# A change to a kernel

A Trainium2 kernel in raw Bass. Each change is traced through the code before it is run; then its result is given, and at the end why.

## The inputs

From the reference program:

~~~python
kernel_name = 'mk_sandwich_d1_jaxref_r8_29bc3e'
~~~

The reference program's inputs, by name, type and shape:

~~~text
L0_attn_hidden_states: float32 [2, 1024, 512]
L0_attn_w_in: float32 [1284, 512]
L0_attn_conv_w: float32 [768, 4]
L0_attn_conv_b: float32 [768]
L0_attn_A_log: float32 [4]
L0_attn_D: float32 [4]
L0_attn_dt_bias: float32 [4]
L0_attn_w_out: float32 [512, 512]
L0_attn_ln1_w: float32 [512]
L0_attn_ln2_w: float32 [512]
L0_attn_gate_w: float32 [1792, 512]
L0_attn_up_w: float32 [1792, 512]
L0_attn_down_w: float32 [512, 1792]
L0_ffn_lora_A: float32 [8, 16, 512]
L0_ffn_lora_B: float32 [8, 512, 16]
L0_ffn_W: float32 [512, 512]
L0_ffn_bias: float32 [512]
L0_ffn_lora_weights: float32 [8]
~~~

## The kernel

This version passes the check below. Parts that the changes do not touch are left out, as marked.

~~~python
from contextlib import ExitStack
import concourse.bass as bass
from concourse import mybir
F32 = mybir.dt.float32
F32R = mybir.dt.float32r
ALU = mybir.AluOpType
ACT = mybir.ActivationFunctionType
P = 128
EPS = 1e-5
BATCH, SEQ, D_MODEL = 2, 1024, 512
HEADS, STATE, TAPS = 4, 128, 4
D_INNER = 512
# ... lines 13 to 16 left out
KD = D_MODEL // P
TILES = 4
BT = TILES * P
# ... lines 20 to 24 left out
CONV = 2 + HEADS
IN_GROUPS = [("dt", 2 * D_INNER + 2 * P, 0)] + \
# ... lines 27 to 29 left out
NG = len(IN_GROUPS)
IN_AT = [[9, 10], [0, 1, 2], [3, 4, 5], [6, 7, 8]]
# ... lines 32 to 35 left out
        self.sem = ctx.enter_context(nc.semaphore(name))
        self.per = per
        self.base = SEED if seeded else 0
    def at(self, block, n=None):
        return (block + self.base) * self.per + (self.per if n is None else n)
# ... lines 41 to 50 left out
def state_space_phase(nc, x, w_in, w_out, conv_w, conv_b, a_log, d_skip, dt_bias, ln1, h_scratch):
    with ExitStack() as ctx:
        def sb(name, shape, dt=F32):
            return ctx.enter_context(nc.sbuf_tensor(name, shape, dt))
# ... lines 55 to 60 left out
        wdt = sb("wdt", [P, KD, 2 * HEADS], F32R)
        wo_hi, wo_lo = sb("wo_hi", [P, HEADS, D_MODEL], F32R), sb("wo_lo", [P, HEADS, D_MODEL], F32R)
        xin = sb("xin", [P, TILES, D_MODEL])
        zt_hi, zt_lo = sb("zt_hi", [P, KD, BT], F32R), sb("zt_lo", [P, KD, BT], F32R)
# ... lines 65 to 86 left out
        y32 = sb("y32", [P, HEADS, P])
        y_hi, y_lo = sb("y_hi", [P, HEADS, P], F32R), sb("y_lo", [P, HEADS, P], F32R)
        ident, upper = sb("ident", [P, P]), sb("upper", [P, P])
        after_f, ones_f = xb32[:, 0, :], xb32[:, 1, :]
        after, ones = sb("after", [P, P], F32R), sb("ones", [P, P], F32R)
        ln1_sb, cw_sb, cb_sb = sb("ln1_sb", [P, KD]), sb("cw_sb", [P, CONV, TAPS]), sb("cb_sb", [P, CONV])
        head_sb = sb("head_sb", [P, 3, HEADS])
        neg_a = sb("neg_a", [P, HEADS])
        mhalf = sb("mhalf", [P, TILES])
        bn = sb("bn", [P, TILES, 6])
        mv = sb("mv", [P, TILES, 2])
        lt = sb("lt", [P, 8, TILES])
# ... lines 99 to 105 stand in the diff
        p_in = [psum("p_in0"), psum("p_in1")]
        p_tr, p_d, p_s, p_y, p_st, p_o = (psum(n) for n in ("p_tr", "p_d", "p_s", "p_y", "p_st", "p_o"))
        ln1_in, par_in, wout_in = (sig(n, 1, False) for n in ("ln1_in", "par_in", "wout_in"))
        win_in = [sig(f"win_in{k}", 1, False) for k in range(KD)]
        x_in = sig("x_in", 32, False)
        xr_in = [sig(f"xr_in{u}", 16, False) for u in range(TILES)]
# ... lines 112 to 117 left out
        dve = {n: sig(n, per) for n, per in dict(
            bn_made=TILES, mean_var=TILES, normed=TILES, zt_lo_made=TILES, tap=4 * CONV, hist=1,
            dt_abs=1, dt_step=14, dt_tail=4, dt_ready=1, xb_copied=4, xb_lo_made=4, wd_made=4, xs_made=4,
            t1=4, t2=4, att_made=4, s_lo_made=4, s_updated=4, y_gated=4, y_lo_made=4, xhat=4, h_made=4).items()}
        act = {n: sig(n, per) for n, per in dict(
            zt_hi_made=TILES, in_out=NG, silu_made=CONV, dt_exp=1, dec_made=4, ecs_made=4, c_hi_made=4, b_hi_made=4,
            xb_hi_made=4, att_hi_made=4, cp_hi_made=4, xs_hi_made=4, s_hi_made=4, y_hi_made=4).items()}
        pool = {n: sig(n, per) for n, per in dict(
# ... lines 126 to 135 stand in the diff
            return cxs(i, 2 * BT, HEADS * BT).rearrange("p (h t) -> p h t", h=HEADS)[:, :, u * P:(u + 1) * P]
        def z_of(i, u):
            v = zs[:, bass.ds((i % 2) * ZS, ZS)]
            return v.rearrange("p (h t) -> p h t", h=HEADS)[:, :, u * P:(u + 1) * P]
        def per_head(v):
            return v.rearrange("p (h o) -> p h o", o=1).broadcast_to([P, HEADS, P])
# ... lines 142 to 147 left out
        def _(sp):
            def load_x(i):
                for b in range(BATCH):
                    src = x_blocks[b, bass.ds(i, 1)].rearrange("o p c d -> (o p) c d")
                    sp.dma_start(xin[:, b * CPB:(b + 1) * CPB, :], src).then_inc(x_in.sem, 16)
# ... lines 153 to 176 left out
            def body(i, first, more):
                if more:
                    sp.wait_ge(s["zt_ps"].sem, s["zt_ps"].at(i))
                    load_x(i + 1)
                if not first:
                    for q in range(1, TILES):
                        store_and_load(i - 1, q)
                if more:
# ... lines 185 to 193 left out
            sp.wait_ge(h_out.sem, h_out.at(BLOCKS - 1))
        @block.tensor
        def _(t):
            for v in pe.values():
                v.seed(t)
            def turn(j):
# ... lines 200 to 210 stand in the diff
                    kind, col, _ = IN_GROUPS[g]
                    if g == 0:
                        t.wait_ge(s["zt_lo_made"].sem, s["zt_lo_made"].at(j))
# ... lines 214 to 227 stand in the diff
                            for l, r in split_passes(wi_hi, wi_lo, zt_hi, zt_lo):
                                ins = nc.tensor.matmul(bank[:, :], l[:, k, col:col + P], r[:, k, :],
# ... lines 230 to 235 stand in the diff
                nc.tensor.matmul(p_d[:, :], after[:, :], flat(r_hi[:, :, :]), start=True, stop=False)
                nc.tensor.matmul(p_d[:, :], after[:, :], flat(r_lo[:, :, :]), start=False, stop=True).then_inc(s["d_ps"].sem, 1)
                t.wait_ge(s["xb_copied"].sem, s["xb_copied"].at(i, q + 1))
                t.wait_ge(s["xs_made"].sem, s["xs_made"].at(i, q))
                for n in range(2):
                    ins = nc.tensor.transpose(p_tr[:, n * P:(n + 1) * P], xb32[:, n, :], ident[:, :])
                ins.then_inc(s["tr_ps"].sem, 1)
                t.wait_ge(s["c_hi_made"].sem, s["c_hi_made"].at(i, q + 1))
                t.wait_ge(s["c_lo_made"].sem, s["c_lo_made"].at(i, q + 1))
                t.wait_ge(s["b_hi_made"].sem, s["b_hi_made"].at(i, q + 1))
                t.wait_ge(s["b_lo_made"].sem, s["b_lo_made"].at(i, q + 1))
                t.wait_ge(s["t2"].sem, s["t2"].at(i, q))
                for n, (l, r) in enumerate(split_passes(b_hi, b_lo, c_hi, c_lo)):
                    ins = nc.tensor.matmul(p_s[:, :], l[:, :], flat(r[:, :, :]), start=(n == 0), stop=(n == 2))
                ins.then_inc(s["sc_ps"].sem, 1)
                t.wait_ge(s["dec_made"].sem, s["dec_made"].at(i, q + 1))
                nc.tensor.matmul(p_d[:, :], ones[:, :], flat(r_hi[:, :, :]), start=True, stop=False)
                nc.tensor.matmul(p_d[:, :], ones[:, :], flat(r_lo[:, :, :]), start=False, stop=True).then_inc(s["cs_ps"].sem, 1)
            def back(i, q):
                t.wait_ge(s["xs_hi_made"].sem, s["xs_hi_made"].at(i, q + 1))
                t.wait_ge(s["xs_lo_made"].sem, s["xs_lo_made"].at(i, q + 1))
                t.wait_ge(s["s_updated"].sem, s["s_updated"].at(i, q))
                for n, (l, r) in enumerate(split_passes(xb_hi, xb_lo, xs_hi, xs_lo)):
                    ins = nc.tensor.matmul(p_st[:, :], l[:, q % 2, 1, :], flat(r[:, :, :]), start=(n == 0), stop=(n == 2))
                ins.then_inc(s["st_ps"].sem, 1)
                t.wait_ge(s["att_hi_made"].sem, s["att_hi_made"].at(i, q + 1))
                t.wait_ge(s["att_lo_made"].sem, s["att_lo_made"].at(i, q + 1))
                t.wait_ge(s["y_gated"].sem, s["y_gated"].at(i, q))
                for n, (l, r) in enumerate(split_passes(xb_hi, xb_lo, att_hi, att_lo)):
                    nc.tensor.matmul(p_y[:, :], l[:, q % 2, 0, :], flat(r[:, q % 2, :, :]), start=(n == 0), stop=False,
                                     skip_group_check=True)
                t.wait_ge(s["cp_hi_made"].sem, s["cp_hi_made"].at(i, q + 1))
                t.wait_ge(s["cp_lo_made"].sem, s["cp_lo_made"].at(i, q + 1))
                t.wait_ge(s["s_hi_made"].sem, s["s_hi_made"].at(i, q + 1))
                t.wait_ge(s["s_lo_made"].sem, s["s_lo_made"].at(i, q + 1))
                for h in range(HEADS):
                    for n, (l, r) in enumerate(split_passes(s_hi, s_lo, cp_hi, cp_lo)):
                        ins = nc.tensor.matmul(p_y[:, h * P:(h + 1) * P], l[:, q % 2, h, :], r[:, q % 2, h, :], start=False,
                                               stop=(h == HEADS - 1 and n == 2), skip_group_check=True)
                ins.then_inc(s["y_ps"].sem, 1)
            def output(i, q):
                t.wait_ge(wo_lo_made.sem, wo_lo_made.at(0, 1))
                t.wait_ge(s["y_hi_made"].sem, s["y_hi_made"].at(i, q + 1))
                t.wait_ge(s["y_lo_made"].sem, s["y_lo_made"].at(i, q + 1))
                t.wait_ge(s["h_made"].sem, s["h_made"].at(i, q))
                n = 0
                for h in range(HEADS):
                    for l, r in split_passes(y_hi, y_lo, wo_hi, wo_lo):
                        ins = nc.tensor.matmul(p_o[:, :], l[:, h, :], r[:, h, :], start=(n == 0), stop=(n == 3 * HEADS - 1))
                        n += 1
                ins.then_inc(s["o_ps"].sem, 1)
            def body(i, first, more):
                if not first:
                    front(i - 1, 3)
                    back(i - 1, 2)
                    project(i, IN_AT[3])
                    output(i - 1, 2)
                project(i, IN_AT[0][:1])
                if not first:
# ... lines 295 to 306 stand in the diff
                output(i, 0)
                front(i, 2)
                back(i, 1)
                if more:
                    project(i + 1, IN_AT[2])
                output(i, 1)
            t.wait_ge(consts.sem, consts.at(0, 5))
# ... lines 314 to 320 stand in the diff
            body(BLOCKS - 1, False, False)
            front(BLOCKS - 1, 3)
            back(BLOCKS - 1, 2)
            output(BLOCKS - 1, 2)
            back(BLOCKS - 1, 3)
            output(BLOCKS - 1, 3)
        @block.scalar
        def _(a):
            for v in act.values():
                v.seed(a)
            def turn(j):
                for u in range(TILES):
                    a.wait_ge(s["zt_ps"].sem, s["zt_ps"].at(j, u + 1))
# ... lines 334 to 347 stand in the diff
                    else:
                        ins = nc.scalar.activation(zs[:, bass.ds((j % 2) * ZS + n * BT, BT)], p_in[g % 2][:, :], ACT.Silu)
                    ins.then_inc(s["in_out"].sem, 1)
            def dt_exp(j):
                a.wait_ge(s["dt_abs"].sem, s["dt_abs"].at(j))
                nc.scalar.activation(dtt[:, 2, :], dtt[:, 1, :], ACT.Exp, scale=-1.0).then_inc(s["dt_exp"].sem, 1)
            def silu(j, first, count):
                a.wait_ge(s["tap"].sem, s["tap"].at(j, TAPS * (first + count)))
                part = cxs(j, first * BT, count * BT)
                nc.scalar.activation(part, part, ACT.Silu).then_inc(s["silu_made"].sem, count)
            def prepare_b(i, q):
                a.wait_ge(s["sc_ps"].sem, s["sc_ps"].at(i, q))
                a.wait_ge(s["xb_copied"].sem, s["xb_copied"].at(i, q + 1))
                nc.scalar.copy(b_hi[:, :], xb32[:, 1, :]).then_inc(s["b_hi_made"].sem, 1)
            def prepare_c(i, q):
                if q == 0:
                    a.wait_ge(s["silu_made"].sem, s["silu_made"].at(i))
                nc.scalar.copy(c_hi[:, :, :], c_of(i, ORDER[q])).then_inc(s["c_hi_made"].sem, 1)
# ... lines 366 to 368 left out
            def front(i, q):
                b = ORDER[q] // CPB
                a.wait_ge(s["y_ps"].sem, s["y_ps"].at(i, q - 1))
                a.wait_ge(s["s_updated"].sem, s["s_updated"].at(i, q - 1))
                nc.scalar.copy(flat(s_hi[:, q % 2, :, :]), flat(state[:, b, :, :])).then_inc(s["s_hi_made"].sem, 1)
                a.wait_ge(s["d_ps"].sem, s["d_ps"].at(i, q + 1))
                a.wait_ge(s["t1"].sem, s["t1"].at(i, q))
                nc.scalar.activation(flat(dec[:, :, :]), p_d[:, :], ACT.Exp).then_inc(s["dec_made"].sem, 1)
                a.wait_ge(s["tr_ps"].sem, s["tr_ps"].at(i, q + 1))
                nc.scalar.copy(xb_hi[:, q % 2, :, :].rearrange("p n t -> p (n t)"), p_tr[:, 0:2 * P]).then_inc(s["xb_hi_made"].sem, 1)
                a.wait_ge(s["cs_ps"].sem, s["cs_ps"].at(i, q + 1))
                a.wait_ge(s["s_decayed"].sem, s["s_decayed"].at(i, q))
                nc.scalar.activation(flat(ecs[:, :, :]), p_d[:, :], ACT.Exp).then_inc(s["ecs_made"].sem, 1)
            def halves(i, q):
                a.wait_ge(s["xs_made"].sem, s["xs_made"].at(i, q + 1))
                a.wait_ge(s["st_ps"].sem, s["st_ps"].at(i, q))
                nc.scalar.copy(flat(xs_hi[:, :, :]), flat(xs32[:, :, :])).then_inc(s["xs_hi_made"].sem, 1)
                a.wait_ge(s["cp_made"].sem, s["cp_made"].at(i, q + 1))
                nc.scalar.copy(flat(cp_hi[:, q % 2, :, :]), flat(cp32[:, :, :])).then_inc(s["cp_hi_made"].sem, 1)
                a.wait_ge(s["att_made"].sem, s["att_made"].at(i, q + 1))
                nc.scalar.copy(flat(att_hi[:, q % 2, :, :]), flat(att32[:, :, :])).then_inc(s["att_hi_made"].sem, 1)
            def back(i, q):
                a.wait_ge(s["y_gated"].sem, s["y_gated"].at(i, q + 1))
                a.wait_ge(s["o_ps"].sem, s["o_ps"].at(i, q))
                nc.scalar.copy(flat(y_hi[:, :, :]), flat(y32[:, :, :])).then_inc(s["y_hi_made"].sem, 1)
# ... lines 394 to 399 left out
            def body(i, first, more):
                if not first:
                    front(i - 1, 3)
                    halves(i - 1, 3)
                    evacuate(i, IN_AT[3][:1])
                    back(i - 1, 2)
# ... lines 406 to 424 stand in the diff
                    evacuate(i + 1, IN_AT[1][1:])
                front(i, 2)
                halves(i, 2)
                if more:
                    evacuate(i + 1, IN_AT[2][:1])
                back(i, 1)
                prepare(i, 3)
                if more:
                    evacuate(i + 1, IN_AT[2][1:])
            wv = cx[:, 0:KD * D_PROJ].rearrange("p (k n) -> p k n", k=KD)
            def split_w(k):
                a.wait_ge(win_scaled.sem, win_scaled.at(0, k + 1))
                nc.scalar.copy(wi_hi[:, k, :], wv[:, k, 0:NW])
                nc.scalar.copy(wdt[:, k, 0:HEADS], wv[:, k, NW:D_PROJ]).then_inc(wi_hi_made.sem, 1)
            for k in range(KD):
                split_w(k)
            turn(0)
            a.wait_ge(par_in.sem, par_in.at(0, 5 * 16))
            nc.scalar.activation(neg_a[:, :], head_sb[:, 0, :], ACT.Exp).then_inc(neg_a_made.sem, 1)
            evacuate(0, IN_AT[1][:1])
            dt_exp(0)
            evacuate(0, IN_AT[1][1:])
            evacuate(0, IN_AT[2])
            a.wait_ge(wout_in.sem, wout_in.at(0, 16))
            nc.scalar.copy(flat(wo_hi[:, :, :]), zs[:, ZS:ZS + HEADS * D_MODEL]).then_inc(wo_hi_made.sem, 1)
            evacuate(0, IN_AT[3])
# ... lines 451 to 456 left out
            front(last, 3)
            halves(last, 3)
            back(last, 2)
            back(last, 3)
        @block.gpsimd
        def _(g):
            for v in pool.values():
                v.seed(g)
            nc.gpsimd.memset(ident[:, :], 0.0).then_inc(mask_made.sem, 1)
# ... lines 466 to 470 left out
            nc.gpsimd.affine_select(out=ident[:, :], in_=ident[:, :], compare_op=ALU.not_equal, fill=1.0, base=0,
# ... lines 472 to 479 left out
            def norm_scales(j):
# ... lines 481 to 484 left out
                ve, rstd, t1, t2, t3, r1, m1, m2 = (lt[:, n, :] for n in range(8))
# ... lines 486 to 493 left out
                do(nc.gpsimd.tensor_scalar(ve, var, EPS, 1.0, ALU.add, ALU.mult))
# ... lines 495 to 500 left out
                do(nc.gpsimd.tensor_tensor(t2, t1, rstd, ALU.mult))
                do(nc.gpsimd.tensor_scalar(m2, m1, -1.0, 1.0, ALU.mult, ALU.mult))
                after_all()
                do(nc.gpsimd.tensor_scalar(t3, t2, EPS, 1.0, ALU.add, ALU.mult))
# ... lines 505 to 511 left out
            def prepare(i, q):
# ... lines 513 to 516 left out
                g.wait_ge(s["cs_ps"].sem, s["cs_ps"].at(i, q))
# ... lines 518 to 530 left out
            def front(i, q):
                u = ORDER[q]
                g.wait_ge(s["ecs_made"].sem, s["ecs_made"].at(i, q + 1))
                g.wait_ge(s["cp_hi_made"].sem, s["cp_hi_made"].at(i, q))
                waits_apart(g, passed_pool)
                nc.gpsimd.tensor_tensor(cp32[:, :, :], c_of(i, u), ecs[:, :, :], ALU.mult).then_inc(s["cp_made"].sem, 1)
                g.wait_ge(s["xs_hi_made"].sem, s["xs_hi_made"].at(i, q + 1))
                nc.gpsimd.tensor_tensor(flat(xs_lo[:, :, :]), flat(xs32[:, :, :]), flat(xs_hi[:, :, :].bitcast(F32)),
                                        ALU.subtract).then_inc(s["xs_lo_made"].sem, 1)
                g.wait_ge(s["cp_hi_made"].sem, s["cp_hi_made"].at(i, q + 1))
                nc.gpsimd.tensor_tensor(flat(cp_lo[:, q % 2, :, :]), flat(cp32[:, :, :]),
                                        flat(cp_hi[:, q % 2, :, :].bitcast(F32)), ALU.subtract).then_inc(s["cp_lo_made"].sem, 1)
                g.wait_ge(s["att_hi_made"].sem, s["att_hi_made"].at(i, q + 1))
                nc.gpsimd.tensor_tensor(flat(att_lo[:, q % 2, :, :]), flat(att32[:, :, :]),
                                        flat(att_hi[:, q % 2, :, :].bitcast(F32)), ALU.subtract).then_inc(s["att_lo_made"].sem, 1)
                g.wait_ge(s["s_lo_made"].sem, s["s_lo_made"].at(i, q + 1))
                decay = ecs[:, :, P - 1:P].broadcast_to([P, HEADS, P])
                nc.gpsimd.tensor_tensor(state[:, u // CPB, :, :], state[:, u // CPB, :, :], decay, ALU.mult)\
                    .then_inc(s["s_decayed"].sem, 1)
            def body(i, first, more):
                if not first:
                    front(i - 1, 3)
                    prepare(i, 0)
                if more:
                    norm_scales(i + 1)
                front(i, 0)
                prepare(i, 1)
                front(i, 1)
                prepare(i, 2)
                front(i, 2)
# ... lines 561 to 576 left out
            front(BLOCKS - 1, 3)
        @block.vector
        def _(v):
            for e in dve.values():
                e.seed(v)
            def stats(j):
                v.wait_ge(x_in.sem, x_in.at(j))
                v.wait_ge(s["ln_scale"].sem, s["ln_scale"].at(j - 1))
                for u in range(TILES):
                    nc.vector.bn_stats(bn[:, u, :], xin[:, u, :]).then_inc(s["bn_made"].sem, 1)
# ... lines 587 to 590 left out
            def normalise(j):
                v.wait_ge(s["ln_scale"].sem, s["ln_scale"].at(j))
                for u in range(TILES):
                    nc.vector.tensor_scalar(xin[:, u, :], xin[:, u, :], lz[:, 0, u:u + 1], lz[:, 1, u:u + 1],
                                            ALU.mult, ALU.add).then_inc(s["normed"].sem, 1)
            def turn(j):
# ... lines 597 to 603 stand in the diff
                    n = IN_GROUPS[g][2]
                    acc = cxs(j, n * BT, BT).rearrange("p (b t) -> p b t", b=BATCH)
                    v.wait_ge(s["in_out"].sem, s["in_out"].at(j, g + 1))
                    if g == 1:
                        v.wait_ge(s["cp_made"].sem, s["cp_made"].at(j - 2))
                    waits_apart(v, passed_vector)
                    nc.vector.tensor_scalar(acc, raw[:, n, :, 0:CW], cw_sb[:, n, 0:1], cb_sb[:, n:n + 1],
                                            ALU.mult, ALU.add).then_inc(s["tap"].sem, 1)
                    for k in range(1, TAPS):
                        v.wait_ge(s["tap"].sem, s["tap"].at(j, (g - 1) * TAPS + k))
                        waits_apart(v, passed_vector)
                        nc.vector.scalar_tensor_tensor(out=acc, in0=raw[:, n, :, k:k + CW], scalar=cw_sb[:, n, k:k + 1],
                                                       in1=acc, op0=ALU.mult, op1=ALU.add).then_inc(s["tap"].sem, 1)
            def keep_history(j):
                v.wait_ge(s["tap"].sem, s["tap"].at(j))
                nc.vector.tensor_copy(raw[:, :, :, 0:TAPS - 1].rearrange("p n b t -> p (n b) t"),
                                      raw[:, :, :, CW:].rearrange("p n b t -> p (n b) t")).then_inc(s["hist"].sem, 1)
            xd, ax, ed, t3, t4, t5, t6, t7 = (dtt[:, n, :] for n in range(8))
            dt_tail = s["dt_tail"]
            def chain(j, n, ins):
# ... lines 624 to 634 stand in the diff
                v.wait_ge(s["dt_exp"].sem, s["dt_exp"].at(j))
                chain(j, 3, nc.vector.tensor_scalar(t3, ed, 2.0, None, ALU.add))
                chain(j, 4, nc.vector.reciprocal(t4, t3))
                chain(j, 5, nc.vector.tensor_tensor(t5, ed, t4, ALU.mult))
                chain(j, 6, nc.vector.tensor_tensor(t6, t5, t5, ALU.mult))
                terms = [1.0 / (2 * k + 1) for k in range(1, 8)]
                nc.vector.tensor_scalar(t7, t6, terms[-1], None, ALU.mult).then_inc(s["dt_step"].sem, 1)
                n = 7
                for c in reversed(terms[:-1]):
                    v.wait_ge(s["dt_step"].sem, s["dt_step"].at(j, n))
                    nc.vector.scalar_tensor_tensor(out=t7, in0=t7, scalar=c, in1=t6, op0=ALU.add, op1=ALU.mult)\
# ... lines 646 to 648 left out
                nc.vector.scalar_tensor_tensor(out=t7, in0=t7, scalar=1.0, in1=t5, op0=ALU.add, op1=ALU.mult)\
# ... lines 650 to 652 left out
            def dt_write(j):
# ... lines 654 to 657 left out
                nc.vector.scalar_tensor_tensor(out=dtv[:, :], in0=t7, scalar=2.0, in1=t3, op0=ALU.mult, op1=ALU.add)\
# ... lines 659 to 668 left out
            def prepare(i, q):
# ... lines 670 to 672 left out
                v.wait_ge(s["tr_ps"].sem, s["tr_ps"].at(i, q))
# ... lines 674 to 681 left out
            def front(i, q):
                u = ORDER[q]
                v.wait_ge(s["xb_hi_made"].sem, s["xb_hi_made"].at(i, q + 1))
                nc.vector.tensor_tensor(xb_lo[:, q % 2, :, :].rearrange("p n t -> p (n t)"), p_tr[:, 0:2 * P],
# ... lines 686 to 689 left out
                v.wait_ge(s["xs_made"].sem, s["xs_made"].at(i, q))
# ... lines 691 to 694 left out
                nc.vector.tensor_tensor(xs32[:, :, :], over_heads(p_tr[:, 0:P]), per_head(wd[:, :]), ALU.mult)\
                    .then_inc(s["xs_made"].sem, 1)
# ... lines 697 to 701 left out
                v.wait_ge(s["sc_ps"].sem, s["sc_ps"].at(i, q + 1))
                nc.vector.tensor_tensor(flat(att32[:, :, :]), p_s[:, :], flat(att32[:, :, :]), ALU.mult)\
                    .then_inc(s["t2"].sem, 1)
                v.wait_ge(s["t2"].sem, s["t2"].at(i, q + 1))
                for h in range(HEADS):
                    ins = nc.vector.scalar_tensor_tensor(out=att32[:, h, :], in0=ident[:, :], scalar=head_sb[:, 1, h:h + 1],
                                                         in1=att32[:, h, :], op0=ALU.mult, op1=ALU.add)
                ins.then_inc(s["att_made"].sem, 1)
            def back(i, q):
                b = ORDER[q] // CPB
                v.wait_ge(s["st_ps"].sem, s["st_ps"].at(i, q + 1))
                v.wait_ge(s["s_decayed"].sem, s["s_decayed"].at(i, q + 1))
                sv = flat(state[:, b, :, :])
                nc.vector.tensor_tensor(sv, p_st[:, :], sv, ALU.add).then_inc(s["s_updated"].sem, 1)
                v.wait_ge(s["y_ps"].sem, s["y_ps"].at(i, q + 1))
                v.wait_ge(s["y_hi_made"].sem, s["y_hi_made"].at(i, q))
                v.wait_ge(s["y_lo_made"].sem, s["y_lo_made"].at(i, q))
                waits_apart(v, passed_vector)
                j, u = (i, ORDER[q]) if q >= 0 else (i - 1, ORDER[q + TILES])
                nc.vector.tensor_tensor(y32[:, :, :], p_y[:, :].rearrange("p (h t) -> p h t", h=HEADS), z_of(j, u), ALU.mult)\
                    .then_inc(s["y_gated"].sem, 1)
            def low_y(i, q):
                v.wait_ge(s["y_hi_made"].sem, s["y_hi_made"].at(i, q + 1))
                nc.vector.tensor_tensor(flat(y_lo[:, :, :]), flat(y32[:, :, :]), flat(y_hi[:, :, :].bitcast(F32)),
                                        ALU.subtract).then_inc(s["y_lo_made"].sem, 1)
            def output(i, q):
                j, n = (i, q) if q >= 0 else (i - 1, q + TILES)
                u = ORDER[n]
                v.wait_ge(xr_in[u].sem, xr_in[u].at(j))
                waits_apart(v, passed_vector)
                keep = lnk[:, bass.ds(j * 2 * TILES, 2 * TILES)]
                nc.vector.tensor_scalar(xr[:, u, :], xr[:, u, :], keep[:, u:u + 1], keep[:, TILES + u:TILES + u + 1],
                                        ALU.mult, ALU.add).then_inc(s["xhat"].sem, 1)
                v.wait_ge(s["xhat"].sem, s["xhat"].at(i, q + 1))
                v.wait_ge(s["o_ps"].sem, s["o_ps"].at(i, q + 1))
                nc.vector.tensor_tensor(xr[:, u, :], p_o[:, :], xr[:, u, :], ALU.add).then_inc(s["h_made"].sem, 1)
            def rest(i, q, before=2):
                if before:
                    back(i, q - 1)
                if before > 1:
                    output(i, q - 2)
                if before:
                    low_y(i, q - 1)
            def body(i, first, more):
                if not first:
                    take_state(i - 1, 3)
                    front(i - 1, 3)
                    rest(i - 1, 3)
                    dt_write(i)
                    convolve(i, CONV_AT[3][:-1])
                    prepare(i, 0)
                    convolve(i, CONV_AT[3][-1:])
                    keep_history(i)
# ... lines 755 to 771 stand in the diff
                    dt_finish(i + 1)
                    convolve(i + 1, CONV_AT[1])
                take_state(i, 2)
                front(i, 2)
                rest(i, 2)
                prepare(i, 3)
                if more:
# ... lines 779 to 787 left out
            def low_w(k):
# ... lines 789 to 791 left out
                nc.vector.tensor_tensor(wdt[:, k, HEADS:], wv[:, k, NW:D_PROJ], wdt[:, k, 0:HEADS].bitcast(F32), ALU.subtract)\
# ... lines 793 to 798 left out
            normalise(0)
# ... lines 800 to 802 left out
            turn(0)
            v.wait_ge(par_in.sem, par_in.at(0, 5 * 16))
            dt_start(0)
# ... lines 806 to 821 left out
            front(last, 3)
            rest(last, 3)
            back(last, 3)
            output(last, 2)
            low_y(last, 3)
            output(last, 3)
def mlp_phase(nc, x, ln2, gate, up, down, lora_a, lora_b, w_ffn, ffn_bias, lora_coef, h_scratch, out):
    with ExitStack() as ctx:
        def sb(name, shape, dt=F32):
            return ctx.enter_context(nc.sbuf_tensor(name, shape, dt))
# ... lines 832 to 835 left out
        D = D_MODEL
        PIECE = 2
# ... lines 838 to 842 left out
        ZT = KD * BT
        zt_hi, zt_lo = sb("zt2_hi", [P, 2 * ZT], F32R), sb("zt2_lo", [P, 2 * ZT], F32R)
# ... lines 845 to 853 left out
        bias = sb("bias", [P, D])
        ident = sb("ident2", [P, P])
# ... lines 856 to 871 left out
        pe = {n: sig(n, per) for n, per in dict(
            g_ps=FT, u_ps=FT, dn_ps=FT, z2_ps=TILES, z3_ps=TILES, f_ps=TILES).items()}
        act = {n: sig(n, per) for n, per in dict(
            silu_made=FT, m_hi_made=FT, gu_hi_made=FT, dn_hi_made=FT, z2_hi_made=TILES, z3_hi_made=TILES).items()}
        dve = {n: sig(n, per) for n, per in dict(
# ... lines 877 to 879 left out
            f_made=TILES, bn_3=TILES, mv_3=TILES, n3_made=TILES).items()}
        pool = {n: sig(n, per) for n, per in dict(
            gu_lo_made=FT, st_h=3 * TILES, sc_h=TILES, st_1=3, sc_1=1, st_2=3, sc_2=1, st_3=3 * TILES, sc_3=TILES,
            x1_made=TILES, out_made=TILES).items()}
# ... lines 884 to 888 left out
        def zts(t, j, first, count):
            return t[:, bass.ds((j % 2) * ZT + first, count)]
# ... lines 891 to 898 left out
        def _(sp):
# ... lines 900 to 915 left out
            def load_piece(c):
                cols = slice(c * PIECE * P, (c + 1) * PIECE * P)
                for n, w in enumerate((gate, up)):
                    sp.dma_start(w_gu[:, :, n, cols], w[:, cols].rearrange("(k p) f -> p k f", p=P)).then_inc(piece_in[c].sem, 16)
                sp.dma_start(w_dn[:, c * PIECE:(c + 1) * PIECE, :],
                             down[cols, :].rearrange("(f p) d -> p f d", p=P)).then_inc(piece_in[c].sem, 16)
# ... lines 922 to 929 left out
            for dst, src in ((z3, lora_a), (fo, lora_b), (coef, lora_coef), (bias, ffn_bias)):
# ... lines 931 to 934 left out
            def body(j, tail, more):
# ... lines 936 to 938 left out
                if more:
                    load_tile(j + 1, 0)
                for u in range(TILES):
                    if more and u + 1 < TILES:
# ... lines 943 to 956 left out
        def _(t):
            for v in pe.values():
                v.seed(t)
            def turn_z2(j, u):
                t.wait_ge(s["z2_made"].sem, s["z2_made"].at(j, u + 1))
                t.wait_ge(s["z2_lo_made"].sem, s["z2_lo_made"].at(j, u))
                for k in range(KD):
                    ins = nc.tensor.transpose(p_x[:, k * P:(k + 1) * P], hz[:, u % 2, k * P:(k + 1) * P], ident[:, :])
                ins.then_inc(s["z2_ps"].sem, 1)
            def turn_z3(j, u, more):
                t.wait_ge(s["z3_made"].sem, s["z3_made"].at(j, u + 1))
                t.wait_ge(s["z3_lo_made"].sem, s["z3_lo_made"].at(j, u))
                if more:
                    t.wait_ge(s["z2_lo_made"].sem, s["z2_lo_made"].at(j + 2, u))
                for k in range(KD):
                    ins = nc.tensor.transpose(p_x[:, k * P:(k + 1) * P], z3[:, k * P:(k + 1) * P], ident[:, :])
# ... lines 973 to 982 left out
            def gate_up(j, f, which):
                n = 0
                bank = (p_g, p_u)[which]
                for k in range(KD):
                    for l, r in split_passes(gu_hi, gu_lo, zt_hi, zt_lo):
                        ins = nc.tensor.matmul(bank[:, :], l[:, f % 2, k, which, :], zts(r, j, k * BT, BT),
# ... lines 989 to 1003 left out
            def body(j, tail, more):
                t.wait_ge(s["z2_lo_made"].sem, s["z2_lo_made"].at(j))
                for f in range(FT):
# ... lines 1007 to 1021 left out
                    if tail and f in Z3_AT:
                        turn_z3(j - 1, Z3_AT[f], more)
                    if tail and f in F_AT:
                        linear(j - 1, F_AT[f])
                    if more and f in F_AT:
# ... lines 1027 to 1041 left out
        def _(a):
            for v in act.values():
                v.seed(a)
            def split_gu(j, n, f):
                cols = slice(f * P, (f + 1) * P)
                a.wait_ge(w_scaled.sem, w_scaled.at(0, (f // PIECE + 1) * KD))
                a.wait_ge(s["u_ps"].sem, s["u_ps"].at(j, n))
                for w in range(2):
                    ins = nc.scalar.copy(gu_hi[:, f % 2, :, w, :], w_gu[:, :, w, cols])
                ins.then_inc(s["gu_hi_made"].sem, 1)
            def split_dn(j, f):
                a.wait_ge(s["dn_ps"].sem, s["dn_ps"].at(j, f - 1))
                nc.scalar.copy(dn_hi[:, f % 2, :], w_dn[:, f, :]).then_inc(s["dn_hi_made"].sem, 1)
            def turn_z2(j, u):
                a.wait_ge(s["z2_ps"].sem, s["z2_ps"].at(j, u + 1))
                a.wait_ge(s["u_ps"].sem, s["u_ps"].at(j - 2))
                nc.scalar.copy(zt_tile(zt_hi, j, u), p_x[:, :].rearrange("p (k t) -> p k t", k=KD))\
                    .then_inc(s["z2_hi_made"].sem, 1)
            def turn_z3(j, u):
                a.wait_ge(s["z3_ps"].sem, s["z3_ps"].at(j, u + 1))
                a.wait_ge(s["f_ps"].sem, s["f_ps"].at(j, u))
                nc.scalar.copy(z3t_hi[:, :, :].rearrange("p k t -> p (k t)"), p_x[:, :]).then_inc(s["z3_hi_made"].sem, 1)
            def body(j, tail, more):
                for f in range(FT):
                    if f < FT - 1:
                        split_gu(j, f, f + 1)
                    elif more:
# ... lines 1069 to 1072 left out
                    if more and f - 1 in F_AT:
# ... lines 1074 to 1079 left out
                    nc.scalar.copy(m_hi[:, f % 2, :], m32[:, :]).then_inc(s["m_hi_made"].sem, 1)
                    if not tail and f == FT - 3:
                        a.wait_ge(lora_added.sem, lora_added.at(0, KD))
                        nc.scalar.copy(we_hi[:, :, :], x1[:, :, :]).then_inc(we_hi_made.sem, 1)
# ... lines 1084 to 1094 left out
        def _(g):
# ... lines 1096 to 1098 left out
            nc.gpsimd.memset(ident[:, :], 0.0).then_inc(ident_zero.sem, 1)
            g.wait_ge(ident_zero.sem, ident_zero.at(0, 1))
            nc.gpsimd.affine_select(out=ident[:, :], in_=ident[:, :], compare_op=ALU.not_equal, fill=1.0, base=0,
                                    pattern=[[-1, P]], channel_multiplier=1).then_inc(consts.sem, 1)
            g.wait_ge(consts.sem, consts.at(0, 2))
            def chain(step, made, j, n0, row, cols, rms):
                mean, var = mv[:, row, cols, 0], mv[:, row, cols, 1]
                t0, t1, t2, t3 = (tmp[:, row, n, cols] for n in range(4))
                def then(n, ins):
                    ins.then_inc(step.sem, 1)
                    g.wait_ge(step.sem, step.at(j, n0 + n))
                    waits_apart(g, passed_pool)
                if rms:
                    then(1, nc.gpsimd.tensor_tensor(t0, mean, mean, ALU.mult))
                    then(2, nc.gpsimd.tensor_tensor(t1, t0, var, ALU.add))
                    then(3, nc.gpsimd.tensor_scalar(t2, t1, EPS, 1.0, ALU.add, ALU.mult))
                    nc.gpsimd.tensor_tensor(scl[:, row, 0, cols], t2, mhalf[:, cols], ALU.pow).then_inc(made.sem, 1)
                else:
                    then(1, nc.gpsimd.tensor_scalar(t2, var, EPS, 1.0, ALU.add, ALU.mult))
                    then(2, nc.gpsimd.tensor_tensor(scl[:, row, 0, cols], t2, mhalf[:, cols], ALU.pow))
                    then(3, nc.gpsimd.tensor_tensor(t0, mean, scl[:, row, 0, cols], ALU.mult))
                    nc.gpsimd.tensor_scalar(scl[:, row, 1, cols], t0, -1.0, 1.0, ALU.mult, ALU.mult).then_inc(made.sem, 1)
            def split_lo(j, n, f):
                cols = slice(f * P, (f + 1) * P)
                g.wait_ge(s["gu_hi_made"].sem, s["gu_hi_made"].at(j, n))
                for w in range(2):
                    ins = nc.gpsimd.tensor_tensor(gu_lo[:, f % 2, :, w, :], w_gu[:, :, w, cols],
                                                  gu_hi[:, f % 2, :, w, :].bitcast(F32), ALU.subtract)
                ins.then_inc(s["gu_lo_made"].sem, 1)
            def norm_h(j, u):
# ... lines 1129 to 1131 left out
                chain(s["st_h"], s["sc_h"], j, 3 * u, H, slice(u, u + 1), True)
            def end(j, u):
                g.wait_ge(s["n3_made"].sem, s["n3_made"].at(j, u + 1))
                nc.gpsimd.tensor_tensor(fo[:, :], fo[:, :], x1[:, u, :], ALU.add).then_inc(s["out_made"].sem, 1)
            def norm_3(j, u):
                g.wait_ge(s["mv_3"].sem, s["mv_3"].at(j, u + 1))
                waits_apart(g, passed_pool)
                chain(s["st_3"], s["sc_3"], j, 3 * u, N3, slice(u, u + 1), False)
# ... lines 1140 to 1144 left out
            def first_sum(j):
                g.wait_ge(x1_in.sem, x1_in.at(j))
                for u in range(TILES):
                    g.wait_ge(s["n1_made"].sem, s["n1_made"].at(j, u + 1))
                    nc.gpsimd.tensor_tensor(x1[:, u, :], x1[:, u, :], hr[:, u, :], ALU.add).then_inc(s["x1_made"].sem, 1)
# ... lines 1150 to 1190 left out
        def _(v):
# ... lines 1192 to 1200 left out
            def scale_weights(c):
                v.wait_ge(piece_in[c].sem, piece_in[c].at(0, 48))
                v.wait_ge(par_in.sem, par_in.at(0, 16))
                cols = slice(c * PIECE * P, (c + 1) * PIECE * P)
# ... lines 1205 to 1219 left out
            def turn_z2(j, u):
                v.wait_ge(s["z2_hi_made"].sem, s["z2_hi_made"].at(j, u + 1))
                nc.vector.tensor_tensor(zt_tile(zt_lo, j, u), p_x[:, :].rearrange("p (k t) -> p k t", k=KD),
                                        zt_tile(zt_hi, j, u).bitcast(F32), ALU.subtract).then_inc(s["z2_lo_made"].sem, 1)
            def sums(j):
# ... lines 1225 to 1227 left out
                for u in range(TILES):
                    nc.vector.tensor_tensor(hr[:, u, :], p_m[u][:, :], hr[:, u, :], ALU.add).then_inc(s["h2_made"].sem, 1)
# ... lines 1230 to 1251 left out
            def linear(j, u):
                v.wait_ge(s["f_ps"].sem, s["f_ps"].at(j, u + 1))
                v.wait_ge(out_done.sem, out_done.at(j, 16 * u))
                nc.vector.tensor_tensor(fo[:, :], p_f[:, :], bias[:, :], ALU.add).then_inc(s["f_made"].sem, 1)
# ... lines 1256 to 1261 left out
            def body(j, tail, more):
                for f in range(FT):
# ... lines 1264 to 1285 left out
                    if not tail:
                        if f % PIECE == 0 and f // PIECE + 1 < PIECES:
                            scale_weights(f // PIECE + 1)
                        if f in LORA_AT:
# ... lines 1290 to 1292 left out
                            nc.vector.tensor_tensor(x1[:, k, :], p_f[:, :], x1[:, k, :], ALU.add).then_inc(lora_added.sem, 1)
# ... lines 1294 to 1368 left out
~~~

## The check

Each version is built for the chip and then run in the instruction-level simulator with its race detector on. The run must end, and the outputs must be finite and agree with the reference within bounds. A version can fail by a data race, a semaphore race, a deadlock, NaN or inf, wrong values, a read of memory that it has not written, or a refusal by the build. The simulator fills memory that was never written with NaN and refuses most reads of bytes that still belong to an earlier tile.

## Change 1, to the kernel above

~~~diff
--- before.py
+++ after.py
@@ -99,7 +99,6 @@
         lz = sb("lz", [P, 2, TILES])
         lnk = sb("lnk", [P, BLOCKS * 2 * TILES])
         DH = TILES * HEADS
-        dtraw = sb("dtraw", [P, TILES, 2 * HEADS])
         dtt = sb("dtt", [P, 8, DH])
         dtv, a_hi, a_lo = sb("dtv", [P, DH]), sb("a_hi", [P, DH], F32R), sb("a_lo", [P, DH])
         wd = sb("wd", [P, HEADS])
@@ -126,10 +125,12 @@
             ln_step=11, ln_scale=1, r_made=4, mdt_made=4, c_lo_made=4, b_lo_made=4, att_lo_made=4, cp_made=4,
             cp_lo_made=4, xs_lo_made=4, s_decayed=4).items()}
         pe = {n: sig(n, per) for n, per in dict(
-            zt_ps=TILES, in_ps=NG, d_ps=4, cs_ps=4, tr_ps=4, sc_ps=4, y_ps=4, st_ps=4, o_ps=4).items()}
+            zt_ps=TILES, in_ps=NG, dt_turned=1, d_ps=4, cs_ps=4, tr_ps=4, sc_ps=4, y_ps=4, st_ps=4, o_ps=4).items()}
         s = {**dve, **act, **pool, **pe}
         passed_pool, passed_vector = (ctx.enter_context(nc.semaphore(n)) for n in ("passed_pool", "passed_vector"))
         block = ctx.enter_context(nc.Block())
+        turn_banks = [p_in[1], p_tr, p_s, p_in[0]]
+        dt_ps = p_tr[:, 2 * P:2 * P + TILES * 2 * HEADS].rearrange("p (u e) -> p u e", u=TILES)
         def cxs(i, first, count):
             return cx[:, bass.ds((i % 2) * CX + first, count)]
         def c_of(i, u):
@@ -200,11 +201,16 @@
                 for u in range(TILES):
                     t.wait_ge(s["normed"].sem, s["normed"].at(j, u + 1))
                     if u == 0:
+                        t.wait_ge(s["in_out"].sem, s["in_out"].at(j - 1, NG - 1))
+                    if u == 1:
+                        t.wait_ge(s["xs_made"].sem, s["xs_made"].at(j - 1, 1))
+                    if u == 2:
+                        t.wait_ge(s["t2"].sem, s["t2"].at(j - 1, 1))
+                    if u == 3:
                         t.wait_ge(s["in_out"].sem, s["in_out"].at(j - 1))
-                    if u >= 2:
-                        t.wait_ge(s["zt_lo_made"].sem, s["zt_lo_made"].at(j, u - 1))
                     for k in range(KD):
-                        ins = nc.tensor.transpose(p_in[u % 2][:, k * P:(k + 1) * P], xin[:, u, k * P:(k + 1) * P], ident[:, :])
+                        ins = nc.tensor.transpose(turn_banks[u][:, k * P:(k + 1) * P], xin[:, u, k * P:(k + 1) * P],
+                                                  ident[:, :])
                     ins.then_inc(s["zt_ps"].sem, 1)
             def project(j, groups):
                 for g in groups:
@@ -214,14 +220,12 @@
                     t.wait_ge(s["in_out"].sem, s["in_out"].at(j, max(g - 1, 0)))
                     bank = p_in[g % 2]
                     if kind == "dt":
-                        for u in range(TILES):
-                            n = 0
-                            for w in (zt_hi, zt_lo):
-                                for k in range(KD):
-                                    ins = nc.tensor.matmul(bank[:, u * 2 * HEADS:(u + 1) * 2 * HEADS],
-                                                           w[:, k, u * P:(u + 1) * P], wdt[:, k, :],
-                                                           start=(n == 0), stop=(n == 2 * KD - 1))
-                                    n += 1
+                        n = 0
+                        for z in (zt_hi, zt_lo):
+                            for k in range(KD):
+                                ins = nc.tensor.matmul(bank[0:2 * HEADS, :], wdt[:, k, :], z[:, k, :],
+                                                       start=(n == 0), stop=(n == 2 * KD - 1))
+                                n += 1
                     else:
                         n = 0
                         for k in range(KD):
@@ -230,6 +234,12 @@
                                                        start=(n == 0), stop=(n == 3 * KD - 1))
                                 n += 1
                     ins.then_inc(s["in_ps"].sem, 1)
+            def turn_dt(j):
+                t.wait_ge(s["in_out"].sem, s["in_out"].at(j, 1))
+                t.wait_ge(s["dt_abs"].sem, s["dt_abs"].at(j - 1))
+                for u in range(TILES):
+                    ins = nc.tensor.transpose(dt_ps[:, u, :], y32[0:2 * HEADS, u, :], ident[0:2 * HEADS, 0:2 * HEADS])
+                ins.then_inc(s["dt_turned"].sem, 1)
             def front(i, q):
                 t.wait_ge(s["r_made"].sem, s["r_made"].at(i, q + 1))
                 t.wait_ge(s["ecs_made"].sem, s["ecs_made"].at(i, q))
@@ -295,12 +305,15 @@
                     back(i, -1)
                 front(i, 0)
                 project(i, IN_AT[0][1:])
+                if more:
+                    turn(i + 1)
                 if not first:
                     output(i, -1)
                 if more:
-                    turn(i + 1)
                     project(i + 1, IN_AT[1][:1])
                 front(i, 1)
+                if more:
+                    turn_dt(i + 1)
                 back(i, 0)
                 if more:
                     project(i + 1, IN_AT[1][1:])
@@ -314,7 +327,9 @@
             turn(0)
             t.wait_ge(wi_lo_made.sem, wi_lo_made.at(0, KD))
             t.wait_ge(wi_lo_pool.sem, wi_lo_pool.at(0, 2))
-            project(0, IN_AT[1] + IN_AT[2] + IN_AT[3])
+            project(0, IN_AT[1][:2])
+            turn_dt(0)
+            project(0, IN_AT[1][2:] + IN_AT[2] + IN_AT[3])
             body(0, True, True)
             with nc.tensor.Fori(1, BLOCKS - 1) as i:
                 body(i, False, True)
@@ -334,14 +349,14 @@
                     if u == 0:
                         a.wait_ge(s["in_ps"].sem, s["in_ps"].at(j - 1))
                     nc.scalar.copy(zt_hi[:, :, u * P:(u + 1) * P],
-                                   p_in[u % 2][:, :].rearrange("p (k t) -> p k t", k=KD)).then_inc(s["zt_hi_made"].sem, 1)
+                                   turn_banks[u][:, :].rearrange("p (k t) -> p k t", k=KD)).then_inc(s["zt_hi_made"].sem, 1)
             def evacuate(j, groups):
                 for g in groups:
                     kind, _, n = IN_GROUPS[g]
                     a.wait_ge(s["in_ps"].sem, s["in_ps"].at(j, g + 1))
                     if kind == "dt":
-                        a.wait_ge(s["dt_abs"].sem, s["dt_abs"].at(j - 1))
-                        ins = nc.scalar.copy(dtraw[:, :, :].rearrange("p u e -> p (u e)"), p_in[g % 2][:, 0:TILES * 2 * HEADS])
+                        a.wait_ge(s["y_lo_made"].sem, s["y_lo_made"].at(j - 1, 0))
+                        ins = nc.scalar.copy(y32[0:2 * HEADS, :, :].rearrange("p u t -> p (u t)"), p_in[g % 2][0:2 * HEADS, :])
                     elif kind == "conv":
                         a.wait_ge(s["hist"].sem, s["hist"].at(j - 1))
                         ins = nc.scalar.copy(raw[:, n, :, TAPS - 1:], p_in[g % 2][:, :].rearrange("p (b t) -> p b t", b=BATCH))
@@ -406,19 +421,20 @@
                     evacuate(i, IN_AT[3][1:])
                     activate(i)
                 evacuate(i, IN_AT[0][:1])
+                front(i, 0)
                 if not first:
                     back(i, -1)
-                front(i, 0)
                 halves(i, 0)
+                evacuate(i, IN_AT[0][1:])
+                if more:
+                    turn(i + 1)
                 prepare(i, 1)
-                evacuate(i, IN_AT[0][1:])
-                if more:
-                    turn(i + 1)
+                if more:
                     evacuate(i + 1, IN_AT[1][:1])
                 front(i, 1)
+                halves(i, 1)
                 if more:
                     dt_exp(i + 1)
-                halves(i, 1)
                 back(i, 0)
                 prepare(i, 2)
                 if more:
@@ -597,7 +613,7 @@
                 for u in range(TILES):
                     v.wait_ge(s["zt_hi_made"].sem, s["zt_hi_made"].at(j, u + 1))
                     cols = slice(u * P, (u + 1) * P)
-                    nc.vector.tensor_tensor(zt_lo[:, :, cols], p_in[u % 2][:, :].rearrange("p (k t) -> p k t", k=KD),
+                    nc.vector.tensor_tensor(zt_lo[:, :, cols], turn_banks[u][:, :].rearrange("p (k t) -> p k t", k=KD),
                                             zt_hi[:, :, cols].bitcast(F32), ALU.subtract).then_inc(s["zt_lo_made"].sem, 1)
             def convolve(j, groups):
                 for g in groups:
@@ -624,11 +640,11 @@
                 ins.then_inc(s["dt_step"].sem, 1)
                 v.wait_ge(s["dt_step"].sem, s["dt_step"].at(j, n))
             def dt_start(j):
-                v.wait_ge(s["in_out"].sem, s["in_out"].at(j, 1))
+                v.wait_ge(s["dt_turned"].sem, s["dt_turned"].at(j))
                 x3 = xd.rearrange("p (u h) -> p u h", u=TILES)
                 bias = head_sb[:, 2:3, :].broadcast_to([P, TILES, HEADS])
-                chain(j, 1, nc.vector.tensor_tensor(x3, dtraw[:, :, 0:HEADS], dtraw[:, :, HEADS:], ALU.add))
-                chain(j, 2, nc.vector.tensor_tensor(x3, x3, bias, ALU.add))
+                chain(j, 1, nc.vector.tensor_tensor(x3, dt_ps[:, :, 0:HEADS], bias, ALU.add))
+                chain(j, 2, nc.vector.tensor_tensor(x3, dt_ps[:, :, HEADS:], x3, ALU.add))
                 nc.vector.scalar_tensor_tensor(out=ax, in0=xd, scalar=-1.0, in1=xd, op0=ALU.mult, op1=ALU.max)\
                     .then_inc(s["dt_abs"].sem, 1)
             def dt_finish(j):
@@ -755,17 +771,21 @@
                 if more:
                     stats(i + 1)
                 if not first:
-                    rest(i, 0)
+                    back(i, -1)
                 take_state(i, 0)
                 front(i, 0)
+                if more:
+                    normalise(i + 1)
+                if not first:
+                    low_y(i, -1)
+                    output(i, -2)
                 prepare(i, 1)
                 if more:
-                    normalise(i + 1)
-                if more:
                     turn(i + 1)
-                    dt_start(i + 1)
                 take_state(i, 1)
                 front(i, 1)
+                if more:
+                    dt_start(i + 1)
                 rest(i, 1, 1 if first else 2)
                 prepare(i, 2)
                 if more:
~~~

### Trace

1. The hunks in order.
 - `dtraw` is dropped from SBUF.
 - PE gains semaphore `dt_turned` (1 per block).
 - `turn_banks = [p_in[1], p_tr, p_s, p_in[0]]`, and `dt_ps` is columns 256 to 287 of `p_tr`.
 - PE `turn` uses the four banks with new waits.
 - The dt projection gives [8, 512] in `p_in[0]`.
 - The new `turn_dt` transposes `y32[0:8, u, :]` into `dt_ps`.
 - The PE body moves `turn` ahead of `output(i, -1)` and adds `turn_dt(i + 1)` after `front(i, 1)`. The preamble adds `turn_dt(0)` after groups 0 and 1.
 - Scalar `turn` reads the new banks. `evacuate` of dt writes `y32[0:8]`. The scalar body is reordered.
 - Vector `turn` reads the new banks. `dt_start` reads `dt_ps` after `dt_turned`. The vector body is reordered.

2. Operands. The dt matmul has stationary `wdt[:, k, :]` [128, 8], moving `z[:, k, :]` [128, 512] and output [8, 512], one full bank of fp32 columns. It runs 8 passes, with start at n=0 and stop at n=7. The transpose takes [8, 128] with an [8, 8] identity to [128, 8], all fp32. `dt_ps` is 4*8 = 32 columns from 256, so it ends at 288 of 512. In `dt_start` each instruction has one PSUM tensor and one SBUF tensor, so the PSUM input rule holds. The bytes [8, 512] are written before scalar reads them, after `in_ps`. These operands stand.

3. Can `turn(i + 1)` overwrite a live bank? Take i=1, j=2.
 - u=0 writes `p_in[1]`. `in_out.at(1, 10)` covers groups 0 to 9, and group 9 is the last on that bank.
 - u=3 writes `p_in[0]` and waits for all 11 groups.
 - u=1 writes `p_tr` and waits `xs_made.at(1, 1)`. Vector `front(1, 0)` makes that after `xb_lo`, which itself follows scalar's `xb_hi`.
 - u=2 writes `p_s` after `t2.at(1, 1)`, its reader.

 Afterwards `project(2, [0])` waits `zt_lo_made.at(2)`, so all four readings by scalar and vector precede `front(1, 1)`, which reuses `p_tr` and `p_s`. Closed by those waits.

4. Is `y32` free for scalar's dt copy? `evacuate(i + 1, [0])` waits `y_lo_made.at(i, 0)`, which is `low_y(i, -1)`. Scalar's own `back(i, -1)` read `y32` earlier. The next vector write is `back(i, 0)` inside `rest(i, 1, ...)`, and vector has passed `dt_start(i + 1)` before it, with its wait `dt_turned.at(i + 1)`. PE's transposes of `y32` are therefore finished. At block 0, `dt_start(0)` waits the same way, and scalar's `dt_exp(0)` orders the later copy after those reads through `dt_abs`. Closed.

5. Is there a cycle in the new order? PE runs `back(i, -1)`, `front(i, 0)`, `project(i, [10])`, `turn(i + 1)`, `output(i, -1)`, `project(i + 1, [0])`. `turn` needs `normed`, which vector gives after `front(i, 0)`. `output(i, -1)` needs `y_lo` and `h_made.at(i, -1)`, which come from vector's `low_y(i, -1)` and `output(i, -2)`. That `output` needs `o_ps.at(i, -1)`, supplied by PE `output(i - 1, 2)` near the start of the body. `low_y` needs scalar `back(i, -1)`, after `front(i, 0)`, which hangs on `y_gated` from vector's `back(i, -1)`. Scalar then reaches `halves(i, 0)`, `evacuate(i, [10])` and `turn(i + 1)`. Later, `dt_start(i + 1)` hangs on `turn_dt(i + 1)` after `front(i, 1)`, and scalar's `dt_exp` comes after `halves(i, 1)`. No cycle appears in the printed lines.

6. `turn_dt(i + 1)` writes bank `p_tr`, whose columns 0 to 255 hold the transposes of `front(i, 1)`. Are the readers of those columns finished? Its waits are `in_out.at(i + 1, 1)` and `dt_abs.at(i)`. With i=1, the first is scalar's dt evacuation, which sits before scalar `front(1, 1)`. The second is vector's `dt_start(1)` of the previous body. Neither follows the reads in question.

7. What does PE `front(1, 1)` wait for after its own transposes? After `tr_ps` it waits `c_hi_made`, `c_lo_made`, `b_hi_made`, `b_lo_made`, `t2.at(1, 1)` and `dec_made.at(1, 2)`. The `xs_made.at(1, 1)` ahead of the transposes belongs to the previous chunk. Scalar increments `dec_made` before its next lines: a wait on `tr_ps`, then `nc.scalar.copy(xb_hi[...], p_tr[:, 0:2 * P])`. So PE, after `dec_made`, issues two matmuls into `p_d` and then four transposes into `p_tr`, with nothing making it wait for `xb_hi_made.at(1, 2)` or `xs_made.at(1, 2)`.

8. Timing of that window. Vector waits `xb_hi_made.at(1, 2)`, then reads `p_tr[:, 0:256]` for `xb_lo`, and later reads `p_tr[:, 0:P]` for `xs32`. These reads begin only after scalar's copy, about when PE, free after two matmuls, starts the transposes. The columns differ: 0 to 255 read, 256 to 287 written. Both lie in one 2 KiB bank, and the transposes have 128 output partitions, so all quadrants are shared. The Trainium skill's PSUM page states that a TensorE write and a ScalarE or VectorE access in the same bank and quadrant at once collide even at disjoint columns, that hardware does not arbitrate, and that guarding is by bank. This suspicion stays open, and it arises in every block that has `more`.

9. The reverse case: can PE `front(i, 2)` write `p_tr` while `dt_start(i + 1)` reads `dt_ps`? `output(i, 0)` precedes `front(i, 2)` on PE and waits `y_lo_made.at(i, 1)`, made by vector's `rest(i, 1, ...)` after `dt_start(i + 1)`. Closed. In the preamble, `turn_dt(0)` follows `zt_lo_made.at(0)` through group 0, so no reader of `p_tr` remains there.

10. Weighing. The dataflow values, the `y32` reuse and the progress of all queues hold. The one fault is the unguarded PE write into `p_tr` beside ScalarE and VectorE reads of the same bank during chunk 1. At byte level the accesses are disjoint, so the forecast rests on the detector treating the bank as the unit, as the check's mention of bank conflicts suggests. A PSUM bank race at `turn_dt(1)` in block 0 is the expected first failure.

Verdict before the run: it fails with a data race (chance of passing: 24 in 100).

### Result

The version failed with a data race.

~~~text
PsumBankConflict: PSUM bank conflict (core 0): PE WRITE(p_tr) and the earlier Activation READ(p_tr) both use PSUM bank 2, partitions 0-31, and nothing orders them: the earlier instruction is Activation instruction #48 and engine PE is only synchronized with Activation instructions through #47.
Prior Instruction I-1675 : ACT TensorCopy wait:S[tr_ps]>=10 out=[dt.float32r@xb_hi_set+256:[[512, 128], [1, 256]]] in=[dt.float32@p_tr_set:[[512, 128], [1, 256]]]  update:S[xb_hi_made]++1
Current Instruction I-462 :  PE Matmult wait:S[dt_abs]>=3 out=[dt.float32@p_tr_set+256:[[512, 128], [1, 8]]] in=[dt.float32@ident_set:[[128, 8], [1, 8]], dt.float32@y32_set:[[512, 8], [1, 128]]] start_tensor_calc=True stop_tensor_calc=True is_transpose=True tile_size=(32, 128) tile_position=(0, 0) 
~~~

## Trying a fix

Steps 6 to 8 found this fault. The PE write is `turn_dt`'s transpose to `p_tr` column 256, gated by `dt_abs` >= 3; the Activation read is `front`'s `xb_hi` copy of `p_tr`, gated by `tr_ps` >= 10. `xs_made.at(j - 1, 2)` orders the write after that copy and both later vector reads.

~~~diff
--- before.py
+++ after.py
@@ -238,4 +238,5 @@
                 t.wait_ge(s["in_out"].sem, s["in_out"].at(j, 1))
                 t.wait_ge(s["dt_abs"].sem, s["dt_abs"].at(j - 1))
+                t.wait_ge(s["xs_made"].sem, s["xs_made"].at(j - 1, 2))
                 for u in range(TILES):
                     ins = nc.tensor.transpose(dt_ps[:, u, :], y32[0:2 * HEADS, u, :], ident[0:2 * HEADS, 0:2 * HEADS])
~~~

The new count is reached by vector `front(i, 1)`, whose `xs32` instruction follows its `xb_lo` read, which itself waits for scalar's `xb_hi` copy, so every chunk 1 reader of the bank is covered. At j=0 the count lies within the seed, as in `turn`. The new risk is a cycle: PE now waits before `back(i, 0)`. The printed waits of vector `front(i, 1)` need only earlier PE work; left-out lines likely agree. A second hidden race remains possible. Chance of passing: 84 in 100.

The patched version passed the check.

The run confirms that the added wait closes the race and causes no deadlock; the patched version was not run on a chip. The patch cures the fault: `xs_made` comes after all three reads of `p_tr`. It gives up an overlap, since PE now waits for chunk 1's `xs32` before `back(i, 0)`. Placing `turn_dt(i + 1)` with its wait after `back(i, 0)` is another place to mend, not run. The forecast's remark on left-out waits is a guess, marked likely.

## Why change 1 failed

The rule comes from the message and the Trainium skill's PSUM page: two engines must be ordered per bank and quadrant, not per byte.

In the first kernel PE's next write to `p_tr` was the next `front`, held by `xs_made.at(i, q)`, which follows all the readers.

A chip is exposed too: overlapping accesses raise `PSUM_COLLISION` and can return wrong data.

The trace in hindsight. Steps 6 and 7 decided it and hold: `dec_made` comes before the scalar copy, and nothing later in PE's waits covers that copy.

Two remarks in the trace are false. Step 2 says that each instruction in `dt_start` has one PSUM tensor and one SBUF tensor; the third, which makes `ax`, reads `xd` twice and no PSUM, so the input rule still holds. Step 10 cites the check's mention of bank conflicts, but the check as printed does not mention them; the fault was still there, as steps 6 and 7 show.

Step 8's "about when PE, free after two matmuls, starts the transposes" is a timing guess. Step 10's doubt, whether the detector takes the bank as the unit, is settled by the message. Block 0 fits the counts if SEED is 2, but its value is not printed.

Step 8's vector reads of `p_tr` were equally unguarded, though the message does not name them. The patched version orders `turn_dt` after them with the same wait, because vector increments `xs_made` at the last of them.

To carry over. When a small PE result is moved into unused columns of a PSUM bank that ScalarE or VectorE reads, check that the new write is ordered after every earlier ScalarE or VectorE access to the bank in the quadrants it writes, and that the semaphore relied on is incremented after that access rather than just before it.
